# Slot residual (high/low split of the transposed expert rows) moved from the vector engine to an accumulating TensorE matmul and a ScalarE copy

A Trainium2 kernel in raw Bass, reviewed for correctness before it was run.

## The reference

~~~python
import numpy as np
import jax
import jax.numpy as jnp
def _softmax(x, axis=-1):
    return jax.nn.softmax(x, axis=axis)
def _gelu(x):
    return jax.nn.gelu(x, approximate=True)
def _silu(x):
    return jax.nn.silu(x)
def _sigmoid(x):
    return jax.nn.sigmoid(x)
def _layernorm(x, axis=-1, eps=1e-05):
    m = jnp.mean(x, axis=axis, keepdims=True)
    v = jnp.var(x, axis=axis, keepdims=True)
    return (x - m) / jnp.sqrt(v + eps)
def _scatter_add(tgt, idx, src, axis=0):
    return tgt.at[idx].add(src)
def _segment_sum(src, seg, n):
    return jax.ops.segment_sum(src, seg, n)
kernel_name = 'mk_seq_postln_d1_jaxref_r8_c85992'
def setup_inputs(seed: int=0):
    np.random.seed(seed)
    _w = jnp.asarray
    def _L0_attn_setup():
        import jax, jax.numpy as jnp
        import numpy as np
        DECAY = 0.95
        EPS = 1e-05
        B, T, D, L = (4, 512, 128, 2)
        def _layer_norm(x, w, b):
            mu = jnp.mean(x, axis=-1, keepdims=True)
            var = jnp.mean(jnp.square(x - mu), axis=-1, keepdims=True)
            return (x - mu) * jax.lax.rsqrt(var + EPS) * w + b
        def _time_mix_layer(x, ln_w, ln_b, Wk, Wv, Wr, Wo):
            normed = _layer_norm(x, ln_w, ln_b)
            k = jnp.einsum('btd,ed->bte', normed, Wk)
            v = jnp.einsum('btd,ed->bte', normed, Wv)
            r = jax.nn.sigmoid(jnp.einsum('btd,ed->bte', normed, Wr))
            kv = k * v
            def step(state, kv_t):
                state = DECAY * state + (1.0 - DECAY) * kv_t
                return (state, state)
            init = jnp.zeros((x.shape[0], x.shape[2]), dtype=x.dtype)
            _, states = jax.lax.scan(step, init, jnp.swapaxes(kv, 0, 1))
            y = r * jnp.swapaxes(states, 0, 1)
            y = jnp.einsum('btd,ed->bte', y, Wo)
            return x + y
        key = jax.random.key(seed)
        ks = jax.random.split(key, 7)
        scale = 1.0 / np.sqrt(D)
        return {'h': jax.random.normal(ks[0], (B, T, D), dtype=jnp.float32), 'ln_w': jnp.ones((L, D), dtype=jnp.float32), 'ln_b': jnp.zeros((L, D), dtype=jnp.float32), 'Wk': jax.random.normal(ks[1], (L, D, D), dtype=jnp.float32) * scale, 'Wv': jax.random.normal(ks[2], (L, D, D), dtype=jnp.float32) * scale, 'Wr': jax.random.normal(ks[3], (L, D, D), dtype=jnp.float32) * scale, 'Wo': jax.random.normal(ks[4], (L, D, D), dtype=jnp.float32) * scale}
    _L0_attn_in = _L0_attn_setup()
    def _L0_ffn_setup():
        import jax, jax.numpy as jnp
        import numpy as np
        B, T, C = (8, 256, 128)
        H = 512
        E = 8
        K = 2
        LOAD_FACTOR = 1.2
        N_LAYER = 12
        def _get_expert_inputs(x, logits, expert_capacity):
            Tt = logits.shape[0]
            Cc = x.shape[1]
            top_k_logits, expert_indices = jax.lax.top_k(logits, K)
            expert_probs = jax.nn.softmax(top_k_logits, axis=-1)
            ei = jnp.swapaxes(expert_indices, 0, 1).ravel()
            one_hot = jax.nn.one_hot(ei, E, dtype=jnp.int32)
            pos = jnp.cumsum(one_hot, axis=0) * one_hot - 1
            pos = pos.reshape(-1, Tt, E)
            pos = jnp.swapaxes(pos, 0, 1)
            pos = jnp.max(pos, axis=2)
            ei = jnp.swapaxes(ei.reshape(-1, Tt), 0, 1)
            buf = jnp.zeros((E, expert_capacity, Cc), x.dtype)
            xr = jnp.repeat(x, K, axis=0)
            expert_inputs = buf.at[ei.ravel(), pos.ravel()].add(xr)
            return (expert_probs, pos, ei, expert_inputs)
        key = jax.random.key(seed)
        ks = jax.random.split(key, 9)
        std = 0.02
        proj_std = 0.02 * (2 * N_LAYER) ** (-0.5)
        return {'x': jax.random.normal(ks[0], (B, T, C), jnp.float32), 'router_w': jax.random.normal(ks[1], (C, E), jnp.float32) * std, 'router_b': jnp.zeros((E,), jnp.float32), 'w_c_fc': jax.random.normal(ks[2], (E, C, H), jnp.float32) * std, 'b_c_fc': jnp.zeros((E, 1, H), jnp.float32), 'w_gate': jax.random.normal(ks[3], (E, C, H), jnp.float32) * std, 'b_gate': jnp.zeros((E, 1, H), jnp.float32), 'w_c_proj': jax.random.normal(ks[4], (E, H, C), jnp.float32) * proj_std, 'b_c_proj': jnp.zeros((E, 1, C), jnp.float32)}
    _L0_ffn_in = _L0_ffn_setup()
    _d = {'L0_attn_h': _L0_attn_in['h'], 'L0_attn_ln_w': _L0_attn_in['ln_w'], 'L0_attn_ln_b': _L0_attn_in['ln_b'], 'L0_attn_Wk': _L0_attn_in['Wk'], 'L0_attn_Wv': _L0_attn_in['Wv'], 'L0_attn_Wr': _L0_attn_in['Wr'], 'L0_attn_Wo': _L0_attn_in['Wo'], 'L0_ffn_router_w': _L0_ffn_in['router_w'], 'L0_ffn_router_b': _L0_ffn_in['router_b'], 'L0_ffn_w_c_fc': _L0_ffn_in['w_c_fc'], 'L0_ffn_b_c_fc': _L0_ffn_in['b_c_fc'], 'L0_ffn_w_gate': _L0_ffn_in['w_gate'], 'L0_ffn_b_gate': _L0_ffn_in['b_gate'], 'L0_ffn_w_c_proj': _L0_ffn_in['w_c_proj'], 'L0_ffn_b_c_proj': _L0_ffn_in['b_c_proj']}
    _x0 = _d['L0_attn_h']
    _d['L0_attn_h'] = jax.random.normal(jax.random.fold_in(jax.random.key(seed), 1), (4, 1024, 128), dtype=_x0.dtype)
    del _x0
    return _d
def reference(L0_attn_h, L0_attn_ln_w, L0_attn_ln_b, L0_attn_Wk, L0_attn_Wv, L0_attn_Wr, L0_attn_Wo, L0_ffn_router_w, L0_ffn_router_b, L0_ffn_w_c_fc, L0_ffn_b_c_fc, L0_ffn_w_gate, L0_ffn_b_gate, L0_ffn_w_c_proj, L0_ffn_b_c_proj):
    def _L0_attn_ref(h, ln_w, ln_b, Wk, Wv, Wr, Wo):
        import jax, jax.numpy as jnp
        import numpy as np
        DECAY = 0.95
        EPS = 1e-05
        B, T, D, L = (4, 512, 128, 2)
        def _layer_norm(x, w, b):
            mu = jnp.mean(x, axis=-1, keepdims=True)
            var = jnp.mean(jnp.square(x - mu), axis=-1, keepdims=True)
            return (x - mu) * jax.lax.rsqrt(var + EPS) * w + b
        def _time_mix_layer(x, ln_w, ln_b, Wk, Wv, Wr, Wo):
            normed = _layer_norm(x, ln_w, ln_b)
            k = jnp.einsum('btd,ed->bte', normed, Wk)
            v = jnp.einsum('btd,ed->bte', normed, Wv)
            r = jax.nn.sigmoid(jnp.einsum('btd,ed->bte', normed, Wr))
            kv = k * v
            def step(state, kv_t):
                state = DECAY * state + (1.0 - DECAY) * kv_t
                return (state, state)
            init = jnp.zeros((x.shape[0], x.shape[2]), dtype=x.dtype)
            _, states = jax.lax.scan(step, init, jnp.swapaxes(kv, 0, 1))
            y = r * jnp.swapaxes(states, 0, 1)
            y = jnp.einsum('btd,ed->bte', y, Wo)
            return x + y
        out = h
        for i in range(Wk.shape[0]):
            out = _time_mix_layer(out, ln_w[i], ln_b[i], Wk[i], Wv[i], Wr[i], Wo[i])
        return out
    def _L0_ffn_ref(x, router_w, router_b, w_c_fc, b_c_fc, w_gate, b_gate, w_c_proj, b_c_proj):
        import jax, jax.numpy as jnp
        import numpy as np
        B, T, C = (8, 256, 128)
        H = 512
        E = 8
        K = 2
        LOAD_FACTOR = 1.2
        N_LAYER = 12
        def _get_expert_inputs(x, logits, expert_capacity):
            Tt = logits.shape[0]
            Cc = x.shape[1]
            top_k_logits, expert_indices = jax.lax.top_k(logits, K)
            expert_probs = jax.nn.softmax(top_k_logits, axis=-1)
            ei = jnp.swapaxes(expert_indices, 0, 1).ravel()
            one_hot = jax.nn.one_hot(ei, E, dtype=jnp.int32)
            pos = jnp.cumsum(one_hot, axis=0) * one_hot - 1
            pos = pos.reshape(-1, Tt, E)
            pos = jnp.swapaxes(pos, 0, 1)
            pos = jnp.max(pos, axis=2)
            ei = jnp.swapaxes(ei.reshape(-1, Tt), 0, 1)
            buf = jnp.zeros((E, expert_capacity, Cc), x.dtype)
            xr = jnp.repeat(x, K, axis=0)
            expert_inputs = buf.at[ei.ravel(), pos.ravel()].add(xr)
            return (expert_probs, pos, ei, expert_inputs)
        Bb, Tt, Cc = x.shape
        logits = jnp.einsum('btc,ce->bte', x, router_w) + router_b
        cap = int(LOAD_FACTOR * K * Tt // E)
        probs, pos, idx, einp = jax.vmap(lambda xb, lb: _get_expert_inputs(xb, lb, cap))(x, logits)
        if Bb % E == 0:
            t = einp.reshape(E, Bb // E, E, cap, Cc)
            t = jnp.swapaxes(t, 0, 2)
        else:
            t = jnp.swapaxes(einp, 0, 1)
        einp2 = t.reshape(E, Bb * cap, Cc)
        h = jnp.einsum('eti,eih->eth', einp2, w_c_fc) + b_c_fc
        g = jnp.einsum('eti,eih->eth', einp2, w_gate) + b_gate
        o = jnp.einsum('eth,eho->eto', jax.nn.silu(h * g), w_c_proj) + b_c_proj
        if Bb % E == 0:
            o = o.reshape(E, Bb // E, E, cap, Cc)
            o = jnp.swapaxes(o, 0, 2)
            o = o.reshape(Bb, E, cap, Cc)
        else:
            o = o.reshape(E, Bb, cap, Cc)
            o = jnp.swapaxes(o, 0, 1)
        def collect(eo, i, p, pr):
            sel = eo[i, p]
            return jnp.sum(pr[..., None] * sel, axis=1)
        return jax.vmap(collect)(o, idx, pos, probs)
    x = L0_attn_h
    x = _layernorm(x + _L0_attn_ref(x, L0_attn_ln_w, L0_attn_ln_b, L0_attn_Wk, L0_attn_Wv, L0_attn_Wr, L0_attn_Wo), axis=-1)
    x = _layernorm(x + _L0_ffn_ref(x, L0_ffn_router_w, L0_ffn_router_b, L0_ffn_w_c_fc, L0_ffn_b_c_fc, L0_ffn_w_gate, L0_ffn_b_gate, L0_ffn_w_c_proj, L0_ffn_b_c_proj), axis=-1)
    return x
_drawn_inputs = setup_inputs
def setup_inputs(seed=0):
    import zlib
    import numpy as np
    out = dict(_drawn_inputs(seed))
    spreads = {'L0_attn_ln_w': (1.0, 0.2),
     'L0_attn_ln_b': (0.0, 0.55),
     'L0_ffn_router_b': (0.0, 0.1),
     'L0_ffn_b_c_fc': (0.0, 0.8),
     'L0_ffn_b_gate': (0.0, 0.8),
     'L0_ffn_b_c_proj': (0.0, 0.1)}
    factors = {'L0_ffn_w_c_fc': 8.0, 'L0_ffn_w_gate': 8.0, 'L0_ffn_w_c_proj': 8.0}
    for name, (base, spread) in spreads.items():
        noise = np.random.default_rng([zlib.crc32(name.encode()), seed]).standard_normal(out[name].shape)
        drawn = base * np.exp(spread * noise) if base else spread * noise
        out[name] = jnp.asarray(drawn.astype(out[name].dtype))
    for name, factor in factors.items():
        out[name] = (out[name] * factor).astype(out[name].dtype)
    return out
~~~

## The kernel before

This version passed the check below.

Parts that the change does not touch are left out, as marked.

~~~python
from contextlib import ExitStack
import numpy as np
import concourse.bass as bass
from concourse import mybir
ALU = mybir.AluOpType
ACT = mybir.ActivationFunctionType
AX = mybir.AxisListType
F32 = mybir.dt.float32
F32R = mybir.dt.float32r
BF16 = mybir.dt.bfloat16
U32 = mybir.dt.uint32
P = 128
B, T, L = 4, 1024, 2
TILES = T // P
HT = TILES // 2
HALF = HT * P
QUARTERS = 4
QT = TILES // QUARTERS
E, K, H = 8, 2, 512
HC = H // P
CAP = int(1.2 * K * T // E)
COLS = CAP + CAP % 2
PART = 104
PARTS = 3
SLOTS = PART * PARTS
GROUPS = -(-E * SLOTS // (4 * P))
ROWS = GROUPS * 4 * P
POINTS = E * HC
FAR = float(1 << 20)
EPS = 1e-5
DECAY = 0.95
assert CAP <= COLS <= SLOTS and L == 2 and K == 2
RING = 3
OUT_RING = 3
SLOT_RING = 3
TENSOR_HEAD = [("turn", 0, 0), ("kvr", 0, 0), ("turn", 0, 1), ("kvr", 0, 1), ("out", 0, 0), ("out", 0, 1),
# ... lines 37 to 40 left out
SCALAR_HEAD = [("turned", 0, 0), ("high", 0, 0), ("kr", 0, 0), ("turned", 0, 1), ("high", 1, 0), ("kr", 0, 1),
# ... lines 42 to 45 left out
VECTOR_HEAD = [("stats", 0, 0), ("stats", 0, 1), ("norm", 0, 0), ("norm", 0, 1), ("mix", 0, 0), ("mix", 0, 1),
# ... lines 47 to 53 left out
POOL_HEAD = [("rstd", 0, 0), ("rstd", 0, 1), ("low", 0, 0), ("low", 1, 0), ("rstd", 0, 2), ("rstd", 0, 3),
# ... lines 55 to 59 left out
FILL = {("weights", 0, 0): 12, ("turn", 0, 0): 5, ("kvr", 0, 0): 5, ("kvr", 0, 1): 1, ("turn", 0, 2): 11,
        ("kvr", 0, 2): 4, ("kvr", 0, 3): 1, ("turn", 0, 4): 3, ("turn", 0, 5): 6, ("turn", 1, 2): 9, ("kvr", 1, 2): 2,
        ("kvr", 1, 3): 2, ("slots", 0, 0): 10}
TENSOR_MIX = {9: [("turn", 0)], 10: [("kvr", 0)], 12: [("turn", 1)], 13: [("kvr", 1)], 14: [("out", 0)],
              17: [("out", 1)], 18: [("turn", 2)], 20: [("kvr", 2)], 21: [("turn", 3)], 22: [("kvr", 3)],
              24: [("out", 2)], 26: [("out", 3)]}
TENSOR_ROUTE = {2: [("turn", 4)], 3: [("turn", 5)], 4: [("logits", 0)], 5: [("logits", 1)], 8: [("count", 0)]}
SCALAR_MIX = {9: [("turned", 0)], 10: [("kr", 0)], 12: [("turned", 1)], 13: [("kr", 1)], 19: [("turned", 2)],
              20: [("kr", 2)], 21: [("turned", 3)], 23: [("kr", 3)]}
SCALAR_ROUTE = {2: [("turned", 4)], 4: [("turned", 5)], 6: [("lead", 0)]}
VECTOR_MIX = {6: [("norm", 0)], 9: [("norm", 1)], 11: [("mix", 0)], 14: [("mix", 1)], 15: [("add", 0), ("stats", 2)],
# ... lines 71 to 73 left out
VECTOR_AHEAD = {27: [("stats", 0)], 31: [("stats", 1)]}
VECTOR_ROUTE = {0: [("norm", 4)], 1: [("norm", 5)], 4: [("top", 0)], 5: [("top", 1), ("choice", 0)], 8: [("rows", 0)]}
VECTOR_COMBINE = {7: [("gather_sum", 0)], 9: [("gather_sum", 1)], 12: [("final_norm", 0)], 13: [("gather_sum", 2)],
                  16: [("final_norm", 1)], 19: [("final_norm", 2)], 22: [("gather_sum", 3)], 25: [("final_norm", 3)]}
VECTOR_COMBINE_LATE = {9: [("gather_sum", 0)], 12: [("gather_sum", 1)], 13: [("final_norm", 0)],
                       16: [("gather_sum", 2)], 17: [("final_norm", 1)], 20: [("gather_sum", 3)],
                       21: [("final_norm", 2)], 28: [("final_norm", 3)]}
POOL_MIX = {15: [("rstd", 2)], 17: [("rstd", 3)], 26: [("rstd", 4)], 31: [("rstd", 5)]}
POOL_AHEAD = {28: [("rstd", 0)], 31: [("rstd", 1)]}
POOL_ROUTE = {6: [("shares", 0)], 10: [("scatter", 0)], 12: [("scatter", 1)], 13: [("scatter", 2)],
              14: [("scatter", 3)], 15: [("scatter", 4)], 16: [("scatter", 5)], 18: [("scatter", 6)],
              20: [("scatter", 7)]}
POOL_COMBINE = {3: [("gather", 0)], 4: [("gather", 1)], 5: [("gather", 2)], 6: [("gather", 3)], 7: [("gather", 4)],
                8: [("gather", 5)], 9: [("gather", 6), ("final_rstd", 0)], 10: [("gather", 7)],
                13: [("final_rstd", 1)], 14: [("final_rstd", 2)], 23: [("final_rstd", 3)]}
PROJECTIONS = ({1: (0,), 2: (1,), 3: (2,)}, {2: (0,), 3: (1, 2)})
SLOT_TURNS = {6: (0, 3), 18: (0, 4), 28: (1, 0), 29: (1, 1), 30: (1, 2)}
VECTOR_TAIL = [("gather_sum", 0), ("gather_sum", 1), ("gather_sum", 2), ("final_norm", 0), ("gather_sum", 3),
               ("final_norm", 1), ("final_norm", 2), ("final_norm", 3)]
POOL_TAIL = [("gather", 0), ("gather", 1), ("gather", 2), ("gather", 3), ("gather", 4), ("gather", 5), ("gather", 6),
             ("gather", 7), ("final_rstd", 0), ("final_rstd", 1), ("final_rstd", 2), ("final_rstd", 3)]
def nth(b, per, k):
    return b * per + k
def step(b, n):
    return nth(b, 4, n + 1) if n < 4 else nth(b, 2, n - 3)
def mixed_by(b):
    return 4 * (max(b, 1) + 1)
def banks_between(b):
    return 2 if b < 2 else 1
def stored(b, i):
# ... lines 104 to 106 left out
def time_mix_moe(nc, h, ln_w, ln_b, Wk, Wv, Wr, Wo, router_w, router_b, w_fc, b_fc, w_gate, b_gate,
                 w_proj, b_proj, out):
    with ExitStack() as ctx:
        def sb(name, shape, dt=F32):
            return ctx.enter_context(nc.sbuf_tensor(name, shape, dt))
        def sem(name):
            return ctx.enter_context(nc.semaphore(name))
        ident = sb("ident", [P, P])
        upto = sb("upto", [P, P], BF16)
        ones = sb("ones", [P, P], BF16)
        decay = sb("decay", [P, HALF])
        power = sb("power", [P, HT])
        expert_id = sb("expert_id", [P, TILES * K * E])
        expert_base = sb("expert_base", [P, TILES * K * E])
        lnw_sb = sb("lnw_sb", [P, L])
        lnb_sb = sb("lnb_sb", [P, L])
        w_mix = sb("w_mix", [P, 4 * L, P])
        router_sb = sb("router_sb", [P, E])
        rbias_sb = sb("rbias_sb", [P, E])
        fc_hi = sb("fc_hi", [P, E, H], F32R)
        fc_lo = sb("fc_lo", [P, E, H], F32R)
        gate_hi = sb("gate_hi", [P, E, H], F32R)
        gate_lo = sb("gate_lo", [P, E, H], F32R)
        proj_sb = sb("proj_sb", [P, E, HC, P])
        bfc_sb = sb("bfc_sb", [P, E, HC])
        bgate_sb = sb("bgate_sb", [P, E, HC])
        bproj_sb = sb("bproj_sb", [P, E, P])
        x_in = sb("x_in", [P, 2, TILES, P])
        x_mid = sb("x_mid", [P, 2, TILES, P])
        normed = sb("normed", [P, TILES, P])
        stats = sb("stats", [P, 2, 3, TILES, 6])
        moments = sb("moments", [P, 2, 3, TILES, 2])
        shifted = sb("shifted", [P, 2, 3, TILES])
        rstd = sb("rstd", [P, 2, 3, TILES])
        normT = sb("normT", [P, T])
        kv_sb = sb("kv_sb", [P, T])
        state = sb("state", [P, T])
# ... lines 144 to 159 left out
        slot_x = sb("slot_x", [P, SLOT_RING, 4, P])
        slotT_hi = sb("slotT_hi", [P, ROWS], F32R)
        slotT_lo = sb("slotT_lo", [P, ROWS], F32R)
        gate_s = sb("gate_s", [P, 2, COLS])
        prod = sb("prod", [P, 2, HC, COLS])
# ... lines 165 to 173 left out
        pair = [[ctx.enter_context(nc.psum_tensor(f"pair{i}{n}", [P, 512], F32)) for n in "gh"] for i in range(2)]
        ps_o = ctx.enter_context(nc.psum_tensor("ps_o", [P, 512], F32))
        bank = [ctx.enter_context(nc.psum_tensor(f"bank{i}", [P, 512], F32)) for i in range(3)]
# ... lines 177 to 188 left out
        slot_rows = nc.dram_tensor("slot_rows", [ROWS, P], F32, kind="Internal").ap()
        expert_rows = nc.dram_tensor("expert_rows", [E * SLOTS, P], F32, kind="Internal").ap()
# ... lines 191 to 228 left out
        rows_step = sem("rows_step")
        rows_made = sem("rows_made")
        rows_reduced = sem("rows_reduced")
        vector_consts = sem("vector_consts")
        pool_consts = sem("pool_consts")
        share_made = sem("share_made")
        zeroed = sem("zeroed")
        rows_zeroed = sem("rows_zeroed")
        scattered = sem("scattered")
        slots_loaded = [sem(f"slots_loaded{g}") for g in range(GROUPS)]
        slots_turned = sem("slots_turned")
        slots_high = sem("slots_high")
        slots_copied = sem("slots_copied")
        weights_high = sem("weights_high")
        weights_split = sem("weights_split")
        g_made = sem("g_made")
        h_made = sem("h_made")
        g_copied = sem("g_copied")
        prod_made = sem("prod_made")
        hidden_made = sem("hidden_made")
        o_made = sem("o_made")
        o_copied = sem("o_copied")
        o_stored = [sem(f"o_stored{i}") for i in range(OUT_RING)]
        gathered = [sem(f"gathered{q}") for q in range(QUARTERS)]
        part_made = sem("part_made")
# ... lines 254 to 266 left out
        def _(sp):
# ... lines 268 to 276 left out
            def load_slots(b, groups):
                for g in groups:
                    if g == 0:
                        sp.wait_ge(scattered, nth(b, 16 * TILES * K, 16 * TILES * K))
                        if later(b):
                            sp.wait_ge(slots_turned, nth(b - 1, GROUPS, GROUPS))
                        else:
                            sp.wait_ge(rows_zeroed, 16 * GROUPS)
                    elif g >= SLOT_RING:
                        sp.wait_ge(slots_turned, nth(b, GROUPS, g - SLOT_RING + 1))
                    sp.dma_start(slot_x[:, g % SLOT_RING, :, :], slot_view[g]).then_inc(slots_loaded[g], 16)
            def store_expert(b, e):
# ... lines 289 to 339 left out
        def _(pe):
# ... lines 341 to 345 left out
            def turn(b, n):
# ... lines 347 to 350 left out
                if n == 0 and b >= 2:
                    pe.wait_ge(turned_sb[1], step(b - 1, 5))
                    pe.wait_ge(slots_copied, nth(b - 2, GROUPS, 4))
                if n == 4 and not later(b):
                    pe.wait_ge(x_added, step(b, 3))
                if n == 4 and later(b):
                    pe.wait_ge(r_copied, mixed_by(b))
                    pe.wait_ge(slots_copied, nth(b - 1, GROUPS, 1))
                if n == 5:
                    pe.wait_ge(turned_sb[1], step(b, 4))
# ... lines 361 to 369 left out
            def kvr(b, n):
# ... lines 371 to 383 left out
                if n == 2 and b >= 2:
                    pe.wait_ge(x_added, step(b, 0))
                    pe.wait_ge(slots_copied, nth(b - 2, GROUPS, 5))
                nc.tensor.matmul(ps_k[:, :], w_mix[:, layer, :], normT[:, half], start=True, stop=True)\
                  .then_inc(k_made, 1)
# ... lines 389 to 414 left out
            def logits(b, half):
# ... lines 416 to 419 left out
                elif half == 0:
                    pe.wait_ge(x_added, mixed_by(b))
                    pe.wait_ge(slots_copied, nth(b - 1, GROUPS, 3))
                else:
                    pe.wait_ge(logits_copied, nth(b, 2, 1))
# ... lines 425 to 429 left out
            def count(b, _):
                if later(b):
                    pe.wait_ge(x_added, mixed_by(b) - 1)
                    pe.wait_ge(slots_copied, nth(b - 1, GROUPS, 2))
                else:
                    pe.wait_ge(logits_copied, nth(b, 2, 2))
# ... lines 436 to 440 left out
                for j in range(TILES - 1):
                    rest = TILES - 1 - j
                    for k in range(K):
                        nc.tensor.matmul(counts[:, j + 1:TILES, k, :], ones[:, :],
                                         chosen[:, j:j + 1, k, :].to_broadcast([P, rest, E]),
                                         start=False, stop=False, skip_group_check=True)
                for j in range(TILES):
                    mm = nc.tensor.matmul(counts[:, :, 1, :], ones[:, :],
                                          chosen[:, j:j + 1, 0, :].to_broadcast([P, TILES, E]),
                                          start=False, stop=(j == TILES - 1), skip_group_check=True)
                mm.then_inc(counts_made, 1)
            stages = {"turn": turn, "kvr": kvr, "out": out, "logits": logits, "count": count}
            def turn_slots(b, g):
# ... lines 454 to 465 left out
                if g < 2 and later(b):
                    pe.wait_ge(slots_copied, nth(b - 1, GROUPS, 4 + g))
                if g >= 3:
                    pe.wait_ge(slots_copied, nth(b, GROUPS, g - 2))
                if g == 3 and b + 1 < B:
                    pe.wait_ge(turned_sb[1], step(b + 1, 5))
                if g == 4 and b + 1 < B:
                    pe.wait_ge(rows_made, b + 2)
                if g == 4 and b + 2 < B:
                    pe.wait_ge(x_added, step(b + 2, 0))
                fill("slots", b, g, bank[g % 3])
                pe.wait_ge(slots_loaded[g], nth(b, 16, 16))
                for j in range(4):
                    mm = nc.tensor.transpose(bank[g % 3][:, P * j:P * j + P], slot_x[:, g % SLOT_RING, j, :],
                                             ident[:, :])
                mm.then_inc(slots_turned, 1)
            def hidden_pair(b, e, j):
                c = e * HC + j
                cols = slice(e * SLOTS, e * SLOTS + COLS)
                chunk = slice(P * j, P * j + P)
                if j == 0:
                    pe.wait_ge(slots_copied, nth(b, GROUPS, (e * SLOTS + COLS - 1) // (4 * P) + 1))
                    if not later(b):
                        pe.wait_ge(weights_split, e + 1)
                if c == 0 and not later(b):
                    for read in (r_copied, k_copied, kv_made):
                        pe.wait_ge(read, nth(1, 4, 4))
                    pe.wait_ge(rows_made, 1)
                if c >= 2 or later(b):
                    pe.wait_ge(prod_made, nth(b, POINTS, c - 1))
                for which, (hi, lo, made) in enumerate(((gate_hi, gate_lo, g_made), (fc_hi, fc_lo, h_made))):
                    ps = pair[c % 2][which][:, 0:COLS]
                    nc.tensor.matmul(ps, hi[:, e, chunk], slotT_hi[:, cols], start=True, stop=False)
                    nc.tensor.matmul(ps, hi[:, e, chunk], slotT_lo[:, cols], start=False, stop=False)
                    nc.tensor.matmul(ps, lo[:, e, chunk], slotT_hi[:, cols], start=False, stop=True).then_inc(made, 1)
            def project(b, e, part):
                if part == 0:
                    pe.wait_ge(hidden_made, nth(b, 2 * E, 2 * e + 2))
                    if e or later(b):
                        pe.wait_ge(o_copied, nth(b, E, e))
                if not later(b) and e == 0 and part == 0:
                    pe.wait_ge(proj_in, 16 * E)
                    pe.wait_ge(x_added, step(1, 3))
                for c in range(HC):
                    mm = nc.tensor.matmul(ps_o[0:PART, P * part:P * part + P],
                                          hidden[:, e % 2, c, PART * part:PART * part + PART], proj_sb[:, e, c, :],
                                          start=(c == 0), stop=(c == HC - 1))
                if part == PARTS - 1:
                    mm.then_inc(o_made, 1)
            def period(b):
                for point in range(POINTS):
                    e, j = divmod(point, HC)
                    hidden_pair(b, e, j)
                    if b + 1 < B:
                        for name, n in TENSOR_ROUTE.get(point, ()):
                            stages[name](b + 1, n)
                    if e > 0:
                        for part in PROJECTIONS[b + 2 < B].get(j, ()):
                            project(b, e - 1, part)
                    if point == 1 and b > 0:
                        for part in range(PARTS):
                            project(b - 1, E - 1, part)
                    if point in SLOT_TURNS:
                        ahead, g = SLOT_TURNS[point]
                        if b + ahead < B:
                            turn_slots(b + ahead, g)
                    if b + 2 < B:
                        for name, n in TENSOR_MIX.get(point, ()):
                            stages[name](b + 2, n)
            pe.wait_ge(consts_made, 6)
            fill("weights", 0, 0, ps_o)
            pe.wait_ge(mix_weights_in, 16 * 4)
            for i in range(4 * L):
                mm = nc.tensor.transpose(pair[0][i // 4][:, P * (i % 4):P * (i % 4) + P], w_raw[:, i, :], ident[:, :])
            mm.then_inc(weights_turned, 1)
            for name, b, n in TENSOR_HEAD:
                stages[name](b, n)
            for g in range(3):
                turn_slots(0, g)
            for b in range(B):
                period(b)
            for part in range(PARTS):
                project(B - 1, E - 1, part)
        @block.scalar
        def _(act):
            def turned(b, n):
                half = n % 2
                last = n // 4
                act.wait_ge(turned_ps[last], step(b, n))
                if last and later(b):
                    act.wait_ge(r_made, mixed_by(b) - 1 + half)
                elif not last and step(b, n) > 2:
                    act.wait_ge(r_made, step(b, n) - 2)
                if n < 2 and b >= 2:
                    act.wait_ge(logits_made, nth(b - 1, 2, half + 1))
                if last and not later(b):
                    act.wait_ge(weights_turned, 1)
                tokens = slice(HALF * half, HALF * half + HALF)
                if not last:
                    nc.scalar.activation(normT[:, tokens], mix_banks(b, n)[0][:, :], ACT.Identity,
                                         bias=lnb_sb[:, n // 2:n // 2 + 1],
                                         scale=lnw_sb[:, n // 2:n // 2 + 1]).then_inc(turned_sb[0], 1)
                else:
                    nc.scalar.activation(route_turned(b)[:, tokens], route_banks(b)[0][:, :], ACT.Copy)\
                      .then_inc(turned_sb[1], 1)
            def kr(b, n):
                half = slice(HALF * (n % 2), HALF * (n % 2) + HALF)
                c = step(b, n)
                act.wait_ge(k_made, c)
                if c > 2:
                    act.wait_ge(state_made, c - 2)
                nc.scalar.activation(kv_sb[:, half], mix_banks(b, n)[1][:, :], ACT.Copy, scale=(1.0 - DECAY) / 2)\
                  .then_inc(k_copied, 1)
                act.wait_ge(r_made, c)
                if c > 2:
                    act.wait_ge(out_made, c - 2)
                nc.scalar.activation(mixed[:, half], mix_banks(b, n)[0][:, :], ACT.Tanh, scale=0.5)\
                  .then_inc(r_copied, 1)
            def lead(b, _):
                act.wait_ge(gap_made, nth(b, 1, 1))
                if later(b):
                    act.wait_ge(share_made, nth(b - 1, 1, 1))
                nc.scalar.activation(gap_t[:, :], gap[:, :], ACT.Tanh, scale=0.5).then_inc(gap_turned, 1)
            stages = {"turned": turned, "kr": kr, "lead": lead}
            def copy_slots(b, g):
                act.wait_ge(slots_turned, nth(b, GROUPS, g + 1))
                if later(b):
                    act.wait_ge(h_made, nth(b - 1, POINTS, HC * min(E, (4 * P * (g + 1) - 1) // SLOTS + 1)))
                nc.scalar.activation(slotT_hi[:, 4 * P * g:4 * P * g + 4 * P], bank[g % 3][:, :], ACT.Copy)\
                  .then_inc(slots_high, 1)
            def high(e, _):
                act.wait_ge(expert_weights_in[e % 2], 32 * (e // 2 + 1))
                nc.scalar.activation(gate_hi[:, e, :], w_in[:, e % 2, 0:H], ACT.Copy)
                nc.scalar.activation(fc_hi[:, e, :], w_in[:, e % 2, H:2 * H], ACT.Copy).then_inc(weights_high, 1)
            def gate_copy(b, e, j):
                c = e * HC + j
                act.wait_ge(g_made, nth(b, POINTS, c + 1))
                if c == 0 and not later(b):
                    act.wait_ge(small_in, 16 * 2)
                if c >= 2 or later(b):
                    act.wait_ge(prod_made, nth(b, POINTS, c - 1))
                nc.scalar.activation(gate_s[:, c % 2, :], pair[c % 2][0][:, 0:COLS], ACT.Identity,
                                     bias=bgate_sb[:, e, j:j + 1]).then_inc(g_copied, 1)
            def silu(b, e, i):
                act.wait_ge(prod_made, nth(b, POINTS, e * HC + 2 * i + 2))
                if e >= 2 or later(b):
                    act.wait_ge(o_made, nth(b, E, e - 1))
                nc.scalar.activation(hidden[:, e % 2, 2 * i:2 * i + 2, 0:COLS], prod[:, e % 2, 2 * i:2 * i + 2, :],
                                     ACT.Silu).then_inc(hidden_made, 1)
            stages["high"] = high
            def period(b):
                for point in range(POINTS):
                    e, j = divmod(point, HC)
                    gate_copy(b, e, j)
                    if j == 0 and e > 0:
                        silu(b, e - 1, 1)
                    if point == 0 and b > 0:
                        silu(b - 1, E - 1, 1)
                    if j == 2:
                        silu(b, e, 0)
                    if b + 1 < B:
                        for name, n in SCALAR_ROUTE.get(point, ()):
                            stages[name](b + 1, n)
                    if point in SLOT_TURNS:
                        ahead, g = SLOT_TURNS[point]
                        if b + ahead < B:
                            copy_slots(b + ahead, g)
                    if b + 2 < B:
                        for name, n in SCALAR_MIX.get(point, ()):
                            stages[name](b + 2, n)
            for i, w in enumerate((Wk, Wv)):
                act.dma_start(w_raw[:, L * i:L * i + L, :], w.rearrange("l e d -> e l d")).then_inc(mix_weights_in, 16)
            with nc.allow_non_contiguous_dma("per-feature columns"):
                act.dma_start(lnw_sb[:, :], ln_w.rearrange("l d -> d l")).then_inc(ln_in, 16)
                act.dma_start(lnb_sb[:, :], ln_b.rearrange("l d -> d l")).then_inc(ln_in, 16)
            act.wait_ge(vector_consts, 2)
            nc.scalar.activation(gap_t[:, :], decay[:, 0:TILES], ACT.Silu)
            act.wait_ge(weights_turned, 1)
            for i in range(2):
                nc.scalar.activation(w_mix[:, 4 * i:4 * i + 4, :],
                                     pair[0][i][:, :].rearrange("p (w d) -> p w d", w=4), ACT.Copy)\
                  .then_inc(weights_copied, 1)
            act.wait_ge(ln_in, 32)
            for name, b, n in SCALAR_HEAD:
                stages[name](b, n)
            for g in range(3):
                copy_slots(0, g)
            for b in range(B):
                period(b)
            silu(B - 1, E - 1, 1)
        @block.vector
        def _(dve):
            def source_of(b, n):
                return (x_in, x_mid, x_in)[n // 2][:, b % 2, :, :]
            def stats_of(b, n):
                norm, half = divmod(n, 2)
                r, last = b % 2, n // 4
                if n == 0:
                    dve.wait_ge(x_loaded[r], 16 * (b // 2 + 1))
                if norm > 0:
# ... lines 666 to 675 left out
            def norm_of(b, n):
                norm, half = divmod(n, 2)
                r, last = b % 2, n // 4
                dve.wait_ge(rstd_made[last], step(b, n))
                if not last and step(b, n) > 2:
                    dve.wait_ge(turned_ps[0], step(b, n) - 2)
                if last and b >= RING:
# ... lines 683 to 685 left out
                for j in range(HT * half, HT * half + HT):
                    i = nc.vector.tensor_scalar(dst[:, j, :], source_of(b, n)[:, j, :], moments[:, r, norm, j, 0:1],
                                                rstd[:, r, norm, j:j + 1], ALU.subtract, ALU.mult)
                i.then_inc(normed_made[last], 1)
            def skip_sum(b, _):
# ... lines 691 to 711 left out
            def add(b, n):
                layer, half = divmod(n, 2)
                tiles = slice(HT * half, HT * half + HT)
                src = x_in[:, b % 2, tiles, :]
                dve.wait_ge(out_made, step(b, n))
                if layer == 0:
                    if b >= 2:
                        dve.wait_ge(skip_made, b - 1)
                        dve.wait_ge(normed_made[0], step(b - 2, 2 + half))
                    dst = x_mid[:, b % 2, tiles, :]
                else:
                    dve.wait_ge(skip_made, b + 1)
                    dst = src
                nc.vector.tensor_tensor(dst, src, out_bank(b, n)[:, :].rearrange("p (j d) -> p j d", d=P), ALU.add)\
                  .then_inc(x_added, 1)
            def slots_low(b, g):
                cols = slice(4 * P * g, 4 * P * g + 4 * P)
                dve.wait_ge(slots_high, nth(b, GROUPS, g + 1))
                nc.vector.tensor_tensor(slotT_lo[:, cols], bank[g % 3][:, :], slotT_hi[:, cols].bitcast(F32),
                                        ALU.subtract).then_inc(slots_copied, 1)
            def top(b, half):
                tiles = range(HT * half, HT * half + HT)
                dve.wait_ge(router_in, 16 * 2)
                dve.wait_ge(logits_made, nth(b, 2, half + 1 if later(b) else 2))
                if later(b):
                    dve.wait_ge(top_index_made, nth(b - 1, 2, half + 1))
                nc.vector.tensor_tensor(logit[:, HT * half:HT * half + HT, :],
                                        route_banks(b)[2][:, HT * E * half:HT * E * half + HT * E]
                                        .rearrange("p (j e) -> p j e", e=E),
                                        rbias_sb[:, :].rearrange("p (o e) -> p o e", o=1).to_broadcast([P, HT, E]),
                                        ALU.add).then_inc(logits_copied, 1)
                dve.wait_ge(logits_copied, nth(b, 2, half + 1))
# ... lines 744 to 754 left out
            def choice(b, _):
# ... lines 756 to 758 left out
                nc.vector.tensor_tensor(gap[:, :], top_v[:, :, 0:1].rearrange("p j o -> p (j o)"),
                                        top_v[:, :, 1:2].rearrange("p j o -> p (j o)"), ALU.subtract)\
                  .then_inc(gap_made, 1)
                dve.wait_ge(top_index_made, nth(b, 2, 2))
# ... lines 763 to 765 left out
                dve.wait_ge(top_copied, nth(b, 1, 1))
                dve.wait_ge(consts_made, 6)
                if later(b):
                    dve.wait_ge(rows_made, nth(b - 1, 1, 1))
# ... lines 770 to 826 left out
            def final_norm(b, q):
                dve.wait_ge(y_rstd_made, nth(b, QUARTERS, q + 1))
                dve.wait_ge(y_moments_made, nth(b, QUARTERS, q + 1))
                for j in range(QT * q, QT * q + QT):
                    i = nc.vector.tensor_scalar(picked[:, j, 0, :], picked[:, j, 1, :], y_moments[:, j, 0:1],
                                                y_rstd[:, j:j + 1], ALU.subtract, ALU.mult)
                i.then_inc(y_normed, 1)
            combine_stages = {"gather_sum": gather_sum, "final_norm": final_norm}
            def product(b, e, j):
                c = e * HC + j
                dve.wait_ge(h_made, nth(b, POINTS, c + 1))
                dve.wait_ge(g_copied, nth(b, POINTS, c + 1))
                if c == 0 and not later(b):
                    dve.wait_ge(weights_split, E)
                if j == 0 and (e >= 2 or later(b)):
# ... lines 842 to 850 left out
                nc.vector.tensor_tensor(o_sb[:, c % OUT_RING, :, :],
                                        ps_o[0:PART, 0:PARTS * P].rearrange("p (i d) -> p i d", d=P),
                                        bproj_sb[0:PART, e:e + 1, :].to_broadcast([PART, PARTS, P]), ALU.add)\
                  .then_inc(o_copied, 1)
            def period(b):
                for point in range(POINTS):
                    e, j = divmod(point, HC)
                    if j == 0 and e > 1:
                        copy_out(b, e - 2)
                    if point in (0, 2) and b > 0:
                        copy_out(b - 1, E - 2 + point // 2)
                    product(b, e, j)
                    if point in SLOT_TURNS:
                        ahead, g = SLOT_TURNS[point]
                        if b + ahead < B:
                            slots_low(b + ahead, g)
                    if b > 0:
                        for name, n in (VECTOR_COMBINE if b + 2 < B else VECTOR_COMBINE_LATE).get(point, ()):
                            combine_stages[name](b - 1, n)
                    if b + 1 < B:
                        for name, n in VECTOR_ROUTE.get(point, ()):
                            stages[name](b + 1, n)
                    if b + 2 < B:
                        for name, n in VECTOR_MIX.get(point, ()):
                            stages[name](b + 2, n)
                    if b + 3 < B:
                        for name, n in VECTOR_AHEAD.get(point, ()):
                            stages[name](b + 3, n)
            nc.vector.memset(decay[:, :], DECAY).then_inc(vector_consts, 1)
            nc.vector.memset(hidden[:, :, :, :], 0.0).then_inc(vector_consts, 1)
            dve.wait_ge(vector_consts, 2)
            for name, b, n in VECTOR_HEAD:
                stages[name](b, n)
            for g in range(3):
                slots_low(0, g)
            for b in range(B):
                period(b)
            copy_out(B - 1, E - 2)
            copy_out(B - 1, E - 1)
            for name, q in VECTOR_TAIL:
                combine_stages[name](B - 1, q)
        @block.gpsimd
        def _(pool):
            def rstd_of(b, n):
                norm, half = divmod(n, 2)
                r, last = b % 2, n // 4
                tiles = slice(HT * half, HT * half + HT)
                pool.wait_ge(moments_made[last], step(b, n))
                nc.gpsimd.tensor_scalar(shifted[:, r, norm, tiles],
# ... lines 900 to 912 left out
            def scatter(b, j):
                if j == 0:
                    pool.wait_ge(rows_made, nth(b, 1, 1))
                    pool.wait_ge(normed_made[1], step(b, 5))
                    if later(b):
                        for g in range(GROUPS):
                            pool.wait_ge(slots_loaded[g], nth(b - 1, 16, 16))
                    else:
                        pool.wait_ge(rows_zeroed, 16 * GROUPS)
                for k in range(K):
                    c = j * K + k
# ... lines 924 to 927 left out
            def low(e, _):
# ... lines 929 to 931 left out
                nc.gpsimd.tensor_tensor(fc_lo[:, e, :], w_in[:, e % 2, H:2 * H], fc_hi[:, e, :].bitcast(F32),
                                        ALU.subtract).then_inc(weights_split, 1)
            stages = {"low": low, "rstd": rstd_of, "shares": shares, "scatter": scatter}
            def gather(b, j):
# ... lines 936 to 944 left out
                for k in range(K):
                    c = j * K + k
                    nc.gpsimd.indirect_dma_start(
                        out=picked[:, j, k, :], out_offset=None, in_=expert_rows,
                        in_offset=bass.IndirectOffsetOnAxis(ap=row_from[:, b % RING, c:c + 1], axis=0),
                        bounds_check=E * SLOTS - 1, oob_is_err=False).then_inc(gathered[q], 16)
            def final_rstd(b, q):
                tiles = slice(QT * q, QT * q + QT)
# ... lines 953 to 976 left out
            nc.gpsimd.memset(slot_x[:, 0, :, :], 0.0).then_inc(zeroed, 1)
            nc.gpsimd.memset(ident[:, :], 0.0).then_inc(pool_consts, 1)
            nc.gpsimd.memset(ones[:, :], 1.0).then_inc(consts_made, 1)
            nc.gpsimd.memset(power[:, :], -0.5).then_inc(consts_made, 1)
            nc.gpsimd.memset(upto[:, :], 1.0).then_inc(pool_consts, 1)
            pool.wait_ge(pool_consts, 2)
            nc.gpsimd.affine_select(out=ident[:, :], in_=ident[:, :], compare_op=ALU.not_equal, fill=1.0, base=0,
                                    pattern=[[-1, P]], channel_multiplier=1).then_inc(consts_made, 1)
            nc.gpsimd.affine_select(out=upto[:, :], in_=upto[:, :], compare_op=ALU.is_ge, fill=0.0, base=0,
                                    pattern=[[1, P]], channel_multiplier=-1).then_inc(consts_made, 1)
            nc.gpsimd.iota(expert_id[:, :], pattern=[[0, TILES * K], [1, E]], base=0, channel_multiplier=0,
                           allow_small_or_imprecise_dtypes=True).then_inc(consts_made, 1)
            nc.gpsimd.iota(expert_base[:, :], pattern=[[0, TILES * K], [SLOTS, E]], base=-1, channel_multiplier=0,
                           allow_small_or_imprecise_dtypes=True).then_inc(consts_made, 1)
            pool.wait_ge(consts_made, 6)
            for name, b, n in POOL_HEAD:
                stages[name](b, n)
# ... lines 994 to 997 left out
_INPUTS = ["L0_attn_h", "L0_attn_ln_w", "L0_attn_ln_b", "L0_attn_Wk", "L0_attn_Wv", "L0_attn_Wr", "L0_attn_Wo",
           "L0_ffn_router_w", "L0_ffn_router_b", "L0_ffn_w_c_fc", "L0_ffn_b_c_fc", "L0_ffn_w_gate",
           "L0_ffn_b_gate", "L0_ffn_w_c_proj", "L0_ffn_b_c_proj"]
def kernel(**inputs):
# ... lines 1002 to 1005 left out
    for name in _INPUTS:
        a = np.ascontiguousarray(inputs[name])
        arrays[f"in_{name}"] = a
        args.append(nc.dram_tensor(f"in_{name}", a.shape, mybir.dt.from_np(a.dtype), kind="ExternalInput").ap())
    args.append(nc.dram_tensor("out_0", (B, T, P), F32, kind="ExternalOutput").ap())
# ... lines 1011 to 1014 left out
~~~

## The change

The expert inputs are split into a rounded float32r high part and a float32r remainder, so that three fast matmuls stand in for an fp32 one. The change takes the remainder off the vector engine. After ScalarE has copied the high part out of a bank, TensorE multiplies it by a negated identity and adds the product into the same bank, so that the bank holds x minus high, and ScalarE copies that out as the low part. The new steps run one point after each slot turn, through a new table `SLOT_RESTS`, so that neither engine waits long for the other.

~~~diff
--- before.py
+++ after.py
@@ -87,8 +87,9 @@
                 8: [("gather", 5)], 9: [("gather", 6), ("final_rstd", 0)], 10: [("gather", 7)],
                 13: [("final_rstd", 1)], 14: [("final_rstd", 2)], 23: [("final_rstd", 3)]}
 PROJECTIONS = ({1: (0,), 2: (1,), 3: (2,)}, {2: (0,), 3: (1, 2)})
 SLOT_TURNS = {6: (0, 3), 18: (0, 4), 28: (1, 0), 29: (1, 1), 30: (1, 2)}
+SLOT_RESTS = {7: (0, 3), 19: (0, 4), 29: (1, 0), 30: (1, 1), 31: (1, 2)}
 VECTOR_TAIL = [("gather_sum", 0), ("gather_sum", 1), ("gather_sum", 2), ("final_norm", 0), ("gather_sum", 3),
                ("final_norm", 1), ("final_norm", 2), ("final_norm", 3)]
 POOL_TAIL = [("gather", 0), ("gather", 1), ("gather", 2), ("gather", 3), ("gather", 4), ("gather", 5), ("gather", 6),
              ("gather", 7), ("final_rstd", 0), ("final_rstd", 1), ("final_rstd", 2), ("final_rstd", 3)]
@@ -127,8 +128,9 @@
         fc_lo = sb("fc_lo", [P, E, H], F32R)
         gate_hi = sb("gate_hi", [P, E, H], F32R)
         gate_lo = sb("gate_lo", [P, E, H], F32R)
         proj_sb = sb("proj_sb", [P, E, HC, P])
+        minus = sb("minus", [P, P], F32R)
         bfc_sb = sb("bfc_sb", [P, E, HC])
         bgate_sb = sb("bgate_sb", [P, E, HC])
         bproj_sb = sb("bproj_sb", [P, E, P])
         x_in = sb("x_in", [P, 2, TILES, P])
@@ -237,8 +239,10 @@
         scattered = sem("scattered")
         slots_loaded = [sem(f"slots_loaded{g}") for g in range(GROUPS)]
         slots_turned = sem("slots_turned")
         slots_high = sem("slots_high")
+        slots_apart = sem("slots_apart")
+        minus_made = sem("minus_made")
         slots_copied = sem("slots_copied")
         weights_high = sem("weights_high")
         weights_split = sem("weights_split")
         g_made = sem("g_made")
@@ -478,8 +482,14 @@
                 for j in range(4):
                     mm = nc.tensor.transpose(bank[g % 3][:, P * j:P * j + P], slot_x[:, g % SLOT_RING, j, :],
                                              ident[:, :])
                 mm.then_inc(slots_turned, 1)
+            def rest_slots(b, g):
+                if not later(b) and g == 0:
+                    pe.wait_ge(minus_made, 1)
+                pe.wait_ge(slots_high, nth(b, GROUPS, g + 1))
+                nc.tensor.matmul(bank[g % 3][:, :], minus[:, :], slotT_hi[:, 4 * P * g:4 * P * g + 4 * P],
+                                 start=False, stop=True, skip_group_check=True).then_inc(slots_apart, 1)
             def hidden_pair(b, e, j):
                 c = e * HC + j
                 cols = slice(e * SLOTS, e * SLOTS + COLS)
                 chunk = slice(P * j, P * j + P)
@@ -524,8 +534,12 @@
                             project(b, e - 1, part)
                     if point == 1 and b > 0:
                         for part in range(PARTS):
                             project(b - 1, E - 1, part)
+                    if point in SLOT_RESTS:
+                        ahead, g = SLOT_RESTS[point]
+                        if b + ahead < B:
+                            rest_slots(b + ahead, g)
                     if point in SLOT_TURNS:
                         ahead, g = SLOT_TURNS[point]
                         if b + ahead < B:
                             turn_slots(b + ahead, g)
@@ -541,8 +555,10 @@
             for name, b, n in TENSOR_HEAD:
                 stages[name](b, n)
             for g in range(3):
                 turn_slots(0, g)
+            for g in range(3):
+                rest_slots(0, g)
             for b in range(B):
                 period(b)
             for part in range(PARTS):
                 project(B - 1, E - 1, part)
@@ -592,8 +608,12 @@
                 if later(b):
                     act.wait_ge(h_made, nth(b - 1, POINTS, HC * min(E, (4 * P * (g + 1) - 1) // SLOTS + 1)))
                 nc.scalar.activation(slotT_hi[:, 4 * P * g:4 * P * g + 4 * P], bank[g % 3][:, :], ACT.Copy)\
                   .then_inc(slots_high, 1)
+            def low_slots(b, g):
+                act.wait_ge(slots_apart, nth(b, GROUPS, g + 1))
+                nc.scalar.activation(slotT_lo[:, 4 * P * g:4 * P * g + 4 * P], bank[g % 3][:, :], ACT.Copy)\
+                  .then_inc(slots_copied, 1)
             def high(e, _):
                 act.wait_ge(expert_weights_in[e % 2], 32 * (e // 2 + 1))
                 nc.scalar.activation(gate_hi[:, e, :], w_in[:, e % 2, 0:H], ACT.Copy)
                 nc.scalar.activation(fc_hi[:, e, :], w_in[:, e % 2, H:2 * H], ACT.Copy).then_inc(weights_high, 1)
@@ -625,8 +645,12 @@
                         silu(b, e, 0)
                     if b + 1 < B:
                         for name, n in SCALAR_ROUTE.get(point, ()):
                             stages[name](b + 1, n)
+                    if point in SLOT_RESTS:
+                        ahead, g = SLOT_RESTS[point]
+                        if b + ahead < B:
+                            low_slots(b + ahead, g)
                     if point in SLOT_TURNS:
                         ahead, g = SLOT_TURNS[point]
                         if b + ahead < B:
                             copy_slots(b + ahead, g)
@@ -645,12 +669,16 @@
                 nc.scalar.activation(w_mix[:, 4 * i:4 * i + 4, :],
                                      pair[0][i][:, :].rearrange("p (w d) -> p w d", w=4), ACT.Copy)\
                   .then_inc(weights_copied, 1)
             act.wait_ge(ln_in, 32)
+            act.wait_ge(consts_made, 6)
+            nc.scalar.activation(minus[:, :], ident[:, :], ACT.Copy, scale=-1.0).then_inc(minus_made, 1)
             for name, b, n in SCALAR_HEAD:
                 stages[name](b, n)
             for g in range(3):
                 copy_slots(0, g)
+            for g in range(3):
+                low_slots(0, g)
             for b in range(B):
                 period(b)
             silu(B - 1, E - 1, 1)
         @block.vector
@@ -723,13 +751,8 @@
                     dve.wait_ge(skip_made, b + 1)
                     dst = src
                 nc.vector.tensor_tensor(dst, src, out_bank(b, n)[:, :].rearrange("p (j d) -> p j d", d=P), ALU.add)\
                   .then_inc(x_added, 1)
-            def slots_low(b, g):
-                cols = slice(4 * P * g, 4 * P * g + 4 * P)
-                dve.wait_ge(slots_high, nth(b, GROUPS, g + 1))
-                nc.vector.tensor_tensor(slotT_lo[:, cols], bank[g % 3][:, :], slotT_hi[:, cols].bitcast(F32),
-                                        ALU.subtract).then_inc(slots_copied, 1)
             def top(b, half):
                 tiles = range(HT * half, HT * half + HT)
                 dve.wait_ge(router_in, 16 * 2)
                 dve.wait_ge(logits_made, nth(b, 2, half + 1 if later(b) else 2))
@@ -859,12 +882,8 @@
                         copy_out(b, e - 2)
                     if point in (0, 2) and b > 0:
                         copy_out(b - 1, E - 2 + point // 2)
                     product(b, e, j)
-                    if point in SLOT_TURNS:
-                        ahead, g = SLOT_TURNS[point]
-                        if b + ahead < B:
-                            slots_low(b + ahead, g)
                     if b > 0:
                         for name, n in (VECTOR_COMBINE if b + 2 < B else VECTOR_COMBINE_LATE).get(point, ()):
                             combine_stages[name](b - 1, n)
                     if b + 1 < B:
@@ -880,10 +899,8 @@
             nc.vector.memset(hidden[:, :, :, :], 0.0).then_inc(vector_consts, 1)
             dve.wait_ge(vector_consts, 2)
             for name, b, n in VECTOR_HEAD:
                 stages[name](b, n)
-            for g in range(3):
-                slots_low(0, g)
             for b in range(B):
                 period(b)
             copy_out(B - 1, E - 2)
             copy_out(B - 1, E - 1)
~~~

## The check

The check is the build for the chip, then a run in the instruction-level simulator with its race detector on. The run must end, and the outputs must be finite and agree with the reference within bounds. The ways it can end:

A. it passes
B. a data race: two accesses to the same memory (SBUF, PSUM or DRAM) that nothing orders, a PSUM bank conflict among them
C. a semaphore race: a wait that different increments can meet, or an increment or clear that is not ordered with a wait and can change what the wait sees
D. deadlock or hang: instructions wait on each other for ever, whether the build finds the cycle, the simulator stops, or the run times out
E. NaN or inf turns up in an output or on the way
F. wrong values: finite, but they differ from the reference by more than the check allows
G. a read of memory that was never written or still holds another tile's data, or an access out of bounds
H. the build refuses the kernel: no space, an operand or instruction that the hardware rules do not allow, or a check of the builder such as low-precision accumulation
I. the chip stops the program with an error

## The review, before the run

**PSUM contents and written-bits (least trust).** `rest_slots` uses `start=False` over all 512 columns of `bank[g % 3]`, so the result depends on the bank's written-bits.

The bank was filled by four calls, `nc.tensor.transpose(bank[g % 3][:, P * j:P * j + P], ...)`, each a start-type TensorE write of 128 columns. The Trainium skill's PSUM page says that a first matmul clears the bits of the whole 2 KiB bank on the quadrants it writes, while keeping the data. It then sets bits only on the columns it writes. The page calls four transposes packed in one bank safe because nothing accumulates on them.

Here something does accumulate:
- After j=0, bits are set on columns 0–127.
- j=1 clears them and sets 128–255, j=2 leaves only 256–383, and j=3 leaves only 384–511.
- The matmul by `minus` then adds on 384–511, giving x − hi as wanted.
- On 0–383 it overwrites, giving −hi.

`low_slots` therefore stores −hi in `slotT_lo` for three quarters of every group. In `hidden_pair`, `hi·slotT_hi + hi·slotT_lo` cancels for those slots. Only the small `lo·slotT_hi` term and the biases remain.

The lost term is large. The weights have std 0.16 over 128 features of unit scale, so it is about 1.8 per hidden element. All values stay finite. `skip_group_check=True` silences the group check that might have objected. No memset or start-once pattern protects the bank, and `fill` runs before the transposes, so it cannot help.

**Order on the bank.** The chain is transposes → `slots_turned` → `copy_slots` → `slots_high` → `rest_slots` → `slots_apart` → `low_slots` → `slots_copied`. Each link is a wait on the producing instruction. Later writers of the bank still wait on `slots_copied`, which now comes after the last read. No route or mix stage falls on the same bank between points 6–7, 18–19 or 28–31: `turn` 2 at point 18 follows the bank-0 wait, and `kvr` 2 at point 20 waits for count 5.

**Counts.** Each group gives one increment of `slots_high`, `slots_apart` and `slots_copied`, in order 0 to 4, so `nth(b, GROUPS, g + 1)` fits. The experts need 1, 2, 2, 3, 4, 4, 5, 5 groups. Group 3 is finished at point 7 and needed at 16. Group 4 is finished at 19 and needed at 24. Groups 0–2 of the next batch are finished at 29–31 and needed at its points 0, 4 and 12.

**Deadlock.** PE at point 7 needs ScalarE's point 6, and ScalarE at point 7 needs PE's point 7. At 29 and 30 both engines do the rest before the next turn. In the head, both finish three turns or copies before three rests. No cycle found.

**SBUF reuse.** `slotT_lo` is now written by ScalarE after `copy_slots` waited for `h_made` of the previous batch, which covers both matmul sets that read it. `minus` is made after `consts_made` 6, and PE waits on `minus_made` once.

**Implied order that moved.** `slots_copied` used to imply that the vector head was finished. `hidden_pair` still waits on `kv_made`, `k_copied`, `r_copied` and `rows_made`, and `project` waits on `x_added`. This looks covered, though some head lines are not shown.

**Build and numerics.** The operands are both float32r into an fp32 bank, as in existing matmuls, here with 512 columns. `minus` adds 512 bytes per partition. Multiplying by −1 is exact, so the scheme itself would be sound if the bits were set.

Chances: A 6%, B 4%, C 1%, D 2%, E 1%, F 82%, G 1%, H 3%, I 0%.

Forecast: F

## The result

The version gave wrong values.

~~~text
output 0 (4, 1024, 128): relative error 8.089e-01 (under 2e-2 is asked for); farthest at (2, 542, 26): -0.03375878557562828 for -4.715997219085693
~~~

## Why

**The fault.** `rest_slots` adds into a bank whose written-bits do not cover it. The lines that conflict are the new matmul with `start=False, stop=True, skip_group_check=True` over `bank[g % 3][:, :]`, and the unchanged loop in `turn_slots` that fills the same bank with four `nc.tensor.transpose(bank[g % 3][:, P * j:P * j + P], ...)`.

The Trainium skill's PSUM page states the rule. A start-type write clears the written-bits of the whole 2 KiB bank on the quadrants it writes, leaves the data, and sets bits only on its own columns. A later write without start adds where the bit is set and overwrites where it is clear.

The printed transposes pass no start flag. The four calls differ only in column and tile, and the old kernel passed. They therefore do not accumulate onto what the bank held before, and each acts alike. Under the rule:

- j=0 leaves bits on columns 0–127.
- j=1 clears those and leaves 128–255.
- j=2 leaves only 256–383.
- j=3 leaves only 384–511.

The data of all four remain, so `copy_slots` reads a correct bank and `slotT_hi` is right. The `minus` matmul then adds on columns 384–511, giving x − hi. On columns 0–383 it overwrites, giving −hi.

`low_slots` copies the result into `slotT_lo`. In `hidden_pair` the first two matmuls use the same `hi[:, e, chunk]`, so on the damaged columns `hi·slotT_hi + hi·slotT_lo` is `hi·x_hi − hi·x_hi`, about zero. What remains is the small `lo·slotT_hi` term, to which the later steps add the biases.

Three of every four slot columns thus give an expert output almost independent of the token. All values stay finite, and a relative error of 8.089e-01 fits. So does the farthest element, where about −0.034 stands for −4.716.

**Why nothing else objected.** The order is sound: `slots_turned`, `slots_high`, `slots_apart` and `slots_copied` link every step, and the run ended with values to compare. `skip_group_check=True` may have hidden an objection by the group check. Dropping it would not cure the sum.

**Repair.** No repair is shown. The only one backed by a run is to go back to `slots_low` on the vector engine, which subtracts outside PSUM accumulation; the kernel with it passed.

One way to keep the new scheme is to let the four turns form one accumulation group in the bank, with start on the first write only. For instance, the loop could issue `nc.tensor.matmul` with `slot_x[:, g % SLOT_RING, j, :]` as the stationary operand, `ident[:, :]` as the moving one, `start=(j == 0)`, `stop=False` and `skip_group_check=True`. The first write clears the bank's bits. The other three find clear bits, overwrite and set them, and the `minus` matmul then adds on all 512 columns. This is not run. It also rests on an fp32 matmul by the identity returning the rows closely enough, which nothing shown measures.

The semaphores, `SLOT_RESTS`, the `minus` tile and the removal of the vector work are not needed to explain the wrong sum.

**Not settled.** The message does not say how many columns were overwritten. If the simulator's transpose cleared bits and set none, all 512 would be −hi, and the cause would still be the same. No intermediate value of `slotT_lo` was printed.

## On a chip

Yes, it would harm a chip: the skill's PSUM page reports that trn2 clears the bits of the whole bank and then overwrites where a bit is clear, with wrong numbers and no error. This also rests on the transposes acting as start-type writes, which that page describes for four of them packed in one bank but which the printed calls do not spell out.

## The review in hindsight

The forecast was right, and for the cause that the result fits. The step that decided it was following the written-bits through all four transposes rather than only the data: "j=1 clears them and sets 128–255, j=2 leaves only 256–383, and j=3 leaves only 384–511." Carrying −hi on into `hidden_pair` showed that the main product cancels, which makes the error large and finite instead of a rounding matter.

One real flaw: the review calls each transpose "a start-type TensorE write" as a plain fact, though the call prints no flag. The code allowed an argument for it. The same bank had other users before the turns, the four calls are alike, and the old kernel passed, so no transpose can be adding to old contents.

## What to carry to other kernels

When a change adds an accumulating matmul to a bank that earlier writes filled in pieces, trace the written-bits as well as the data: each start-type write clears the bits of the whole 2 KiB bank on the quadrants it writes. Several start-type writes to disjoint columns of one bank keep their data while the bank is only read, but a later add overwrites the columns whose bits a later start write cleared. Where such pieces are to be added to after later pieces have been written, check that, of the writes to them since the bank was handed over, only the first in that bank and quadrant has start (or, on trn2, that the region was set to 0 by a memset and none has), that the first covers every quadrant the others write, and that the pieces use disjoint columns. Treat a skipped group check as a place to do this trace by hand.
